# A change to a kernel

A Trainium2 kernel in raw Bass. Each change is traced through the code before it is run; then its result is given, and at the end why.

## The inputs

From the reference program:

~~~python
kernel_name = 'mk_vit_tower_d2_tok_img1024_r4_8de3d7'
~~~

The reference program's inputs, by name, type and shape:

~~~text
x: float32 [128, 3, 128, 128]
L0_tok_pixel_masks: float32 [4, 1, 168, 168]
L0_tok_conv_w: float32 [256, 3, 14, 14]
L0_tok_class_emb: float32 [256]
L0_tok_la_ln_q_g: float32 [256]
L0_tok_la_ln_q_b: float32 [256]
L0_tok_la_wq: float32 [256, 256]
L0_tok_la_ln_kv_g: float32 [256]
L0_tok_la_ln_kv_b: float32 [256]
L0_tok_la_wkv: float32 [256, 512]
L0_tok_la_proj_w: float32 [256, 256]
L0_tok_la_proj_b: float32 [256]
L0_tok_ga_ln_q_g: float32 [256]
L0_tok_ga_ln_q_b: float32 [256]
L0_tok_ga_wq: float32 [256, 256]
L0_tok_ga_ln_kv_g: float32 [256]
L0_tok_ga_ln_kv_b: float32 [256]
L0_tok_ga_wkv: float32 [256, 512]
L0_tok_ga_proj_w: float32 [256, 256]
L0_tok_ga_proj_b: float32 [256]
L0_tok_mod_w: float32 [256, 256]
L0_tok_mod_b: float32 [256]
L0_attn_Wq: float32 [256, 256]
L0_attn_bq: float32 [256]
L0_attn_Wk: float32 [256, 256]
L0_attn_bk: float32 [256]
L0_attn_Wv: float32 [256, 256]
L0_attn_bv: float32 [256]
L0_attn_Wo: float32 [256, 256]
L0_ffn_router_w: float32 [256, 8]
L0_ffn_w1: float32 [8, 256, 1024]
L0_ffn_b1: float32 [8, 1024]
L0_ffn_w2: float32 [8, 1024, 256]
L0_ffn_b2: float32 [8, 256]
L0_ffn_gamma: float32 [8, 256]
L0_ffn_beta: float32 [8, 256]
L1_attn_Wqkv: float32 [768, 256]
L1_attn_Wout: float32 [256, 256]
L1_ffn_base_W: float32 [256, 256]
L1_ffn_base_b: float32 [256]
L1_ffn_shared_A: float32 [16, 256]
L1_ffn_shared_B: float32 [256, 16]
L1_ffn_routed_A: float32 [6, 16, 256]
L1_ffn_routed_B: float32 [6, 256, 16]
L1_ffn_router_W: float32 [6, 256]
L1_ffn_router_b: float32 [6]
~~~

## The kernel

This version passes the check below. Parts that the changes do not touch are left out, as marked.

~~~python
from contextlib import ExitStack
import concourse.bass as bass
from concourse import mybir
ALU = mybir.AluOpType
ACT = mybir.ActivationFunctionType
AX = mybir.AxisListType.X
F32 = mybir.dt.float32
F32R = mybir.dt.float32r
U32 = mybir.dt.uint32
P = 128
C = 256
CH = C // P
# ... lines 13 to 21 left out
E, FF = 8, 1024
FC = FF // P
BT = 2
NB = T // BT
BW = BT * P
PIECES = 8
# ... lines 28 to 36 left out
def vision_tower(nc, d, out):
    ctx = ExitStack()
    with ctx:
        def sb(name, shape, dt=F32, scope=None):
            return (scope or ctx).enter_context(nc.sbuf_tensor(name, shape, dt))
        sems = {}
        def sem(name):
            if name not in sems:
                sems[name] = ctx.enter_context(nc.semaphore(name))
            return sems[name]
# ... lines 47 to 51 left out
        iota = sb("iota", [P, 8])
# ... lines 53 to 66 left out
        wkv_raw = sb("wkv_raw", [P, CH, 2 * C], F32, tok)
        wkv_hi = sb("wkv_hi", [P, CH, 2 * C], F32R, tok)
        wkv_lo = sb("wkv_lo", [P, CH, 2 * C], F32R, tok)
        xraw = sb("xraw", [P, NP, KC, P], F32, tok)
        x_hi = sb("x_hi", [P, NP, KC * P], F32R, tok)
        x_lo = sb("x_lo", [P, NP, KC * P], F32R, tok)
        pe_sb = sb("pe_sb", [P, NP * C], F32, tok)
        xn = sb("xn", [P, NP * C], F32, tok)
        xg_hi = sb("xg_hi", [P, 2, C], F32R, tok)
        xg_lo = sb("xg_lo", [P, 2, C], F32R, tok)
        kv_sb = sb("kv_sb", [P, NP + 1, 2 * C], F32, tok)
        prod = sb("prod", [P, (NP + 1) * C], F32, tok)
        vprod = sb("vprod", [P, (NP + 1) * C], F32, tok)
        red = sb("red", [P, C], F32, tok)
        redn = sb("redn", [P, C], F32, tok)
        red_sum = sb("red_sum", [P, C], F32, tok)
        redT = sb("redT", [P, C], F32, tok)
        q_sb = sb("q_sb", [P, C], F32, tok)
        g_q = red_sum
        sc = sb("sc", [P, (NP + 1) * H8], F32, tok)
        smax = sb("smax", [P, H8], F32, tok)
        pr = sb("pr", [P, NP * H8], F32, tok)
        den = sb("den", [P, H8], F32, tok)
        rden = sb("rden", [P, H8], F32, tok)
        attn = sb("attn", [P, (NP + 1) * H8], F32, tok)
        agg = sb("agg", [P, C], F32, tok)
        aggT = sb("aggT", [P, C], F32, tok)
        local = sb("local", [P, NW * C], F32, tok)
        w_q = sb("w_q", [P, CH, C], F32, tok)
        w_proj = sb("w_proj", [P, CH, C], F32, tok)
        w_mod = sb("w_mod", [P, CH, C], F32, tok)
        w_gq = sb("w_gq", [P, CH, C], F32, tok)
        w_gkv = sb("w_gkv", [P, CH, 2 * C], F32, tok)
        w_gproj = sb("w_gproj", [P, CH, C], F32, tok)
        vecs = sb("vecs", [P, 2 * len(VECS)], F32, tok)
        rows = sb("rows", [P, len(ROWS) * C], F32, tok)
        localT = sb("localT", [P, 2, C], F32, tok)
        gnT = wc_raw[:, 0:2, :]
        tok.close()
        w_raw = sb("w_raw", [P, 4 * CH * FF])
        w1raw = [w_raw[:, i * CH * FF:(i + 1) * CH * FF] for i in range(2)]
        w2raw = [w_raw[:, (2 + i) * CH * FF:(3 + i) * CH * FF] for i in range(2)]
        s_slot = [w_raw[:, 2 * C + i * T * C:2 * C + (i + 1) * T * C] for i in range(3)]
        a_w = [sb(f"a_w{i}", [P, CH, QKV]) for i in range(2)]
        a_wo = [sb(f"a_wo{i}", [P, CH, C]) for i in range(2)]
        att = ExitStack()
        a_bias = sb("a_bias", [64, QKV], F32, att)
        bias_r = sb("bias_r", [64, QKV], F32R, att)
        a_xn = sb("a_xn", [P, 2, C], F32, att)
        a_xT = sb("a_xT", [P, 2, C], F32, att)
        a_qkv = sb("a_qkv", [P, T, QKV], F32, att)
        a_s = sb("a_s", [P, T * T * H16], F32, att)
        a_prod = sb("a_prod", [P, 4, T * C], F32, att)
        g_kv = a_prod[:, 0:2, :].rearrange("p a b -> p (a b)")[:, 0:NW * 2 * C]\
            .rearrange("p (n c) -> p n c", n=NW)
        a_p = sb("a_p", [P, T * T * H16], F32, att)
        a_max = sb("a_max", [P, T * H16], F32, att)
        a_den = sb("a_den", [P, T * H16], F32, att)
        a_rden = sb("a_rden", [P, T * H16], F32, att)
        a_o = sb("a_o", [P, T * C], F32, att)
# ... lines 127 to 136 stand in the diff
        xT_lo = sb("xT_lo", [P, CH, T * P], F32R, moe)
        gel = sb("gel", [P, 2, BW], F32, moe)
        hid_hi = sb("hid_hi", [P, FC, BW], F32R, moe)
        hid_lo = sb("hid_lo", [P, FC, BW], F32R, moe)
        b1 = [sb(f"b1_{i}", [P, FC], F32, moe) for i in range(2)]
        b2 = [sb(f"b2_{i}", [P, C], F32, moe) for i in range(2)]
        gam = [sb(f"gam{i}", [P, C], F32, moe) for i in range(2)]
        beta = sb("beta", [E, C], F32, moe)
        w_rt = sb("w_rt", [P, CH, E], F32, moe)
        lg = sb("lg", [P, T, E], F32, moe)
        top = sb("top", [P, T, 8], F32, moe)
        topi = sb("topi", [P, T, 8], U32, moe)
        topf = sb("topf", [P, T, 2], F32, moe)
        tw = sb("tw", [P, T, 2], F32, moe)
        te = sb("te", [P, T, 2], F32, moe)
        tsum = sb("tsum", [P, T], F32, moe)
        trec = sb("trec", [P, T], F32, moe)
        hot = sb("hot", [P, 2, T, E], F32, moe)
        gates = sb("gates", [P, T, E], F32, moe)
        gat_e = sb("gat_e", [P, E * T], F32, moe)
        gT = sb("gT", [E, T, P], F32, moe)
        xb = sb("xb", [P, BT * C], F32, moe)
        res = sb("res", [P, BT * C], F32, moe)
        nr = sb("nr", [P, 2, BT * C], F32, moe)
        gm = sb("gm", [P, BT * C], F32, moe)
        bst = sb("bst", [P, BT, 6], F32, moe)
        bmv = sb("bmv", [P, BT, 2], F32, moe)
# ... lines 164 to 169 stand in the diff
        z_b = sb("z_b", [LOW, C], F32, lora)
        z_base = sb("z_base", [P, CH, C], F32, lora)
        z_rows = sb("z_rows", [P, C + E6], F32, lora)
        z_xn = sb("z_xn", [P, 2, C], F32, lora)
        z_xT = sb("z_xT", [P, T, C], F32, lora)
        z = sb("z", [P, T, ZW], F32, lora)
        z_s = sb("z_s", [P, T, LOW], F32, lora)
        z_l = sb("z_l", [P, T, E6], F32, lora)
        z_max = sb("z_max", [P, T], F32, lora)
        z_p = sb("z_p", [P, T, E6], F32, lora)
        z_g = sb("z_g", [P, T, 8], F32, lora)
        z_top = sb("z_top", [P, T, 8], F32, lora)
        z_topi = sb("z_topi", [P, T, 8], U32, lora)
        z_topf = sb("z_topf", [P, T, 2], F32, lora)
        z_tw = sb("z_tw", [P, T, 2], F32, lora)
        z_sum = sb("z_sum", [P, T], F32, lora)
        z_rec = sb("z_rec", [P, T], F32, lora)
        z_hot = sb("z_hot", [P, 2, T, E6], F32, lora)
        z_sw = sb("z_sw", [P, T, E6], F32, lora)
        z_sT = sb("z_sT", [P, 2, P], F32, lora)
        z_o = sb("z_o", [P, T, C], F32, lora)
        lora.close()
        block = ctx.enter_context(nc.Block())
        def phase(eng, n):
            eng.drain().then_inc(sem("phase_ended"), 1)
            eng.wait_ge(sem("phase_ended"), 5 * n)
        def mm3(pe, dst, a, b, start, stop):
            pe.matmul(dst, a[0], b[0], start=start, stop=False)
            pe.matmul(dst, a[0], b[1], start=False, stop=False)
            return pe.matmul(dst, a[1], b[0], start=False, stop=stop)
        def mm_rows(pe, dst, aT, w, a, b):
            for c in range(CH):
                last = pe.matmul(dst, aT[:, c * P:(c + 1) * P], w[:, c, a:b], start=(c == 0), stop=(c == CH - 1))
            return last
        def turn(pe, dst, src):
            for c in range(CH):
                last = pe.transpose(dst[:, c * P:(c + 1) * P], src[:, c * P:(c + 1) * P], ident[:, :])
            return last
        class Chain:
            def __init__(self, eng, name):
                self.eng, self.sem, self.n = eng, sem(name), 0
            def __call__(self, ins):
                ins.then_inc(self.sem, 1)
                self.n += 1
                self.eng.wait_ge(self.sem, self.n)
        SET = {"class": 1, "attention 0": 2, "experts": 1, "attention 1": 0, "low rank": 1}
        BEFORE = {"class": 0, "attention 0": 0, "experts": 1, "attention 1": NW, "low rank": 2}
        BATCHES = [("class", 0, NW), ("attention 0", 0, NW - 1), ("class", NW, T), ("attention 0", NW - 1, NW), ("attention 0", NW, T),
                   ("experts", 0, T), ("attention 1", 0, T), ("low rank", 0, T)]
        def batch_of(which, part):
            n = [i for i, b in enumerate(BATCHES) if b[0] == which][part]
            return (NW + n,) + BATCHES[n][1:] + (SET[which],)
        def inverse_std(pool, n, a=0, b=T, i=0):
            pool.wait_ge(sem("var_made"), n + 1)
            pool.tensor_tensor(rstd[i][:, a:b], veps[i][:, a:b], mhalf[:, a:b], ALU.pow).then_inc(sem("rstd_made"), 1)
        def shift_of(dve, n, a=0, b=T, i=0):
            dve.wait_ge(sem("rstd_made"), n + 1)
            dve.scalar_tensor_tensor(out=nmr[i][:, a:b], in0=mv[i][:, a:b, 0], scalar=-1.0, in1=rstd[i][:, a:b],
                                     op0=ALU.mult, op1=ALU.mult).then_inc(sem("nmr_made"), 1)
        def tile_stats(dve, which, t, src):
# ... lines 230 to 234 left out
        def add_eps(dve, which, part):
            n, a, b, i = batch_of(which, part)
            dve.wait_ge(sem(f"aggr_made{i}"), T * BEFORE[which] + b)
            dve.tensor_scalar(veps[i][:, a:b], mv[i][:, a:b, 1], 1e-5, None, ALU.add).then_inc(sem("var_made"), 1)
        def end_stats(dve, which, part=0):
            add_eps(dve, which, part)
            shift_of(dve, *batch_of(which, part))
        def normalized_scales(act, which, part=0):
            act.wait_ge(sem("nmr_made"), batch_of(which, part)[0] + 1)
# ... lines 244 to 453 left out
        def token_out(dve, n, b=1):
# ... lines 455 to 457 left out
            tile_stats(dve, "attention 0", n, h_at(n))
# ... lines 459 to 521 left out
        def round_dve(dve, n, first, last):
# ... lines 523 to 529 left out
            for k in range(NP):
# ... lines 531 to 533 left out
                if not last and k == 5:
                    shift_of(dve, n + 1)
# ... lines 536 to 616 left out
        def act_end(act):
# ... lines 618 to 626 left out
                    act.wait_ge(sem("q_done"), NW + 1)
                    act.activation(g_q[:, :], bank(4), ACT.Copy, scale=C ** -0.5).then_inc(sem("q_made"), 1)
                if s >= 2:
                    copy_gkv(act, s - 1)
                if s == 2:
                    exponent(act, NW - 1)
                if s == 6:
                    copy_aggT(act, NW - 1)
            copy_gkv(act, NW - 1)
            normalized_scales(act, "attention 0", 0)
            norm_x(act, 0, 0)
            norm_x(act, 0, 1)
            for t in range(NW):
                copy_xT(act, 0, t)
                if t == 0:
                    normalized_scales(act, "class", 1)
                    norm_g(act, NW)
                if t + 2 == NW - 1:
                    normalized_scales(act, "attention 0", 1)
                if t + 2 < NW:
                    norm_x(act, 0, t + 2)
                if t:
                    copy_qkv(act, 0, t - 1)
                if t == 1:
                    affine_g(act, NW)
                if t == 2:
                    copy_gkv(act, NW)
                if t == 3:
                    exponent(act, NW)
                if t == 6:
                    copy_aggT(act, NW)
            copy_qkv(act, 0, NW - 1)
            normalized_scales(act, "attention 0", 2)
            norm_x(act, 0, NW)
            copy_xT(act, 0, NW)
            copy_qkv(act, 0, NW)
        def pool_end(pool):
            inverse_std(pool, *batch_of("class", 0))
            inverse_std(pool, *batch_of("attention 0", 0))
            value_prod(pool, NW - 1)
            inverse_std(pool, *batch_of("class", 1))
            pool_scores(pool, 0, 0, 2)
            inverse_std(pool, *batch_of("attention 0", 1))
            value_prod(pool, NW)
            pool_scores(pool, 0, 2, 5)
            inverse_std(pool, *batch_of("attention 0", 2))
            pool_scores(pool, 0, 5, T)
        def dve_end(dve, link):
            add_eps(dve, "class", 0)
            copy_localT(dve, NW - 2)
            shift_of(dve, *batch_of("class", 0))
            score(dve, NW - 1)
            token_out(dve, NW - 2)
            add_eps(dve, "attention 0", 0)
            weigh(dve, NW - 1)
            shift_of(dve, *batch_of("attention 0", 0))
            split_bias(dve)
            aggregate(dve, NW - 1)
            add_local(dve, NW - 1)
            local_stats(dve, NW - 1)
# ... lines 687 to 699 stand in the diff
            dve_scores(dve, link, 0, 3)
            dve.wait_ge(sem("cls_bias"), 1)
            dve.wait_ge(sem("proj_done"), NW + 1)
            dve.tensor_tensor(h_at(NW), bank(7), redT[:, :], ALU.add).then_inc(sem("patch_made"), 1)
            dve.wait_ge(sem("patch_made"), NW + 1)
            tile_stats(dve, "attention 0", NW, h_at(NW))
            add_eps(dve, "attention 0", 2)
            dve_scores(dve, link, 0, 4)
            shift_of(dve, *batch_of("attention 0", 2))
            for t in range(5, T + 1):
                dve_scores(dve, link, 0, t)
        ENDS = {"qkv_made": 2 * T, "s_made": 2, "exp_made": 2, "p_made": 2}
        HALF = T // 2
        VALUES_ON_POOL = (0, 2, 5, 8)
        SUMS_ON_DVE = (1, 3, 6, 9)
        def seen(layer, name, count):
            return count + layer * ENDS.get(name, T)
        def keys(layer, t):
            return T if layer == 0 else t + 1
        def score_jobs(layer, t):
            jobs = [("row", t + 1, t % 3 == 2 if layer == 0 else t % 2 == 1)]
            if layer == 0 and t:
                jobs.append(("column", t, True))
            return jobs
        def pool_jobs(layer):
            return [(t, kind, n) for t in range(T) for kind, n, pooled in score_jobs(layer, t) if pooled]
        def of_query(x, t, n):
            return x[:, t * T * H16:(t * T + n) * H16]
        def score_products(eng, kind, t, n, slot):
            first, second = (C, 0) if kind == "row" else (0, C)
            return eng.tensor_tensor(slot[:, 0:n * C].rearrange("p (s c) -> p s c", s=n), a_qkv[:, 0:n, first:first + C],
                                     a_qkv[:, t, second:second + C].unsqueeze(1).broadcast_to([P, n, C]), ALU.mult)
        def score_place(kind, t, n):
            s4 = a_s[:, :].rearrange("p (t s h) -> p t s h", t=T, s=T)
            return s4[:, t, 0:n, :] if kind == "row" else s4[:, 0:n, t, :]
        def value_products(eng, layer, t, slot):
            n = keys(layer, t)
            return eng.tensor_tensor(slot[:, 0:n * C].rearrange("p (s h d) -> p s h d", s=n, d=D16),
                                     a_qkv[:, 0:n, 2 * C:3 * C].rearrange("p s (h d) -> p s h d", d=D16),
                                     of_query(a_p, t, n).rearrange("p (s h) -> p s h", s=n).unsqueeze(3)
                                     .broadcast_to([P, n, H16, D16]), ALU.mult)
        VALUES_ON_DVE = [t for t in range(T) if t not in VALUES_ON_POOL]
        def value_slot(t):
            if t in VALUES_ON_POOL:
                return a_prod[:, 2 + VALUES_ON_POOL.index(t) % 2, :]
            return a_prod[:, VALUES_ON_DVE.index(t) % 2, :]
        def wait_value_slot(eng, layer, t):
            mine = VALUES_ON_POOL if t in VALUES_ON_POOL else VALUES_ON_DVE
            i = mine.index(t)
            if i >= 2:
                eng.wait_ge(sem("a_o_turned"), seen(layer, "o_turned", mine[i - 2] + 1))
        def pool_scores(pool, layer, first, last):
            before = len(pool_jobs(0)) * layer
            for i, (t, kind, n) in enumerate(pool_jobs(layer)):
                if first <= t < last:
                    pool.wait_ge(sem("a_qkv_made"), seen(layer, "qkv_made", 2 * t + 1))
                    if i >= 2:
                        pool.wait_ge(sem("a_pool_prod_used"), before + i - 1)
                    score_products(pool, kind, t, n, s_slot[1 + i % 2]).then_inc(sem("a_pool_prod_made"), 1)
        def pool_attention(pool, layer):
            if layer == 1:
                inverse_std(pool, *batch_of("attention 1", 0))
                pool_scores(pool, layer, 0, T)
            for t in VALUES_ON_POOL:
                if t in (VALUES_ON_POOL[0], VALUES_ON_POOL[2]):
# ... lines 765 to 770 stand in the diff
                pe.wait_ge(sem("ones_made"), 5)
                pe.wait_ge(sem("bias_split"), 2)
            turn_x(pe, layer, 0)
        def turn_x(pe, layer, t):
            pe.wait_ge(sem("a_xn_made"), seen(layer, "xn_made", t + 1))
            if t >= 2:
                pe.wait_ge(sem("a_xT_made"), seen(layer, "xT_made", t - 1))
            turn(pe, bank(t % 2), a_xn[:, t % 2, :]).then_inc(sem("a_turned"), 1)
        def project_tile(pe, layer, t, turn_next):
            if turn_next:
                turn_x(pe, layer, t + 1)
            pe.wait_ge(sem("a_xT_made"), seen(layer, "xT_made", t + 1))
            if t >= 2:
                pe.wait_ge(sem("a_qkv_made"), seen(layer, "qkv_made", 2 * (t - 1)))
            for dst, a, b in ((bank(2 + t % 2, 0, 2 * C), 0, 2 * C), (bank(4 + t % 2), 2 * C, 3 * C)):
                if layer == 0:
                    pe.matmul(dst, pick[:, :], bias_r[:, a:b], start=True, stop=False)
                for c in range(CH):
                    last = pe.matmul(dst, a_xT[:, t % 2, c * P:(c + 1) * P], a_w[layer][:, c, a:b],
                                     start=(layer == 1 and c == 0), stop=(c == CH - 1))
            last.then_inc(sem("a_qkv_done"), 1)
        def pe_attention(pe, layer):
            wo = a_wo[layer]
            def turn_o(t):
                if t >= 2:
                    pe.wait_ge(sem("a_oT_made"), seen(layer, "oT_made", t - 1))
                if t in SUMS_ON_DVE:
                    pe.wait_ge(sem("a_o_made"), len(SUMS_ON_DVE) * layer + SUMS_ON_DVE.index(t) + 1)
                    turn(pe, bank(t % 2), a_o[:, t * C:(t + 1) * C]).then_inc(sem("a_o_turned"), 1)
                    return
                if t in VALUES_ON_POOL:
                    pe.wait_ge(sem("a_pool_values_made"), len(VALUES_ON_POOL) * layer + VALUES_ON_POOL.index(t) + 1)
                else:
                    summed = [q for q in VALUES_ON_DVE if q not in SUMS_ON_DVE]
                    pe.wait_ge(sem("a_dve_values_made"), len(summed) * layer + summed.index(t) + 1)
                ns = keys(layer, t)
                for c in range(CH):
                    for k in range(ns):
                        last = pe.matmul(bank(t % 2, c * P, (c + 1) * P), value_slot(t)[:, k * C + c * P:k * C + (c + 1) * P],
                                         ident[:, :], start=(k == 0), stop=(k == ns - 1))
                last.then_inc(sem("a_o_turned"), 1)
            if layer == 1:
                pe_start_attention(pe, layer)
                for t in range(T):
                    project_tile(pe, layer, t, t + 1 < T)
            def project_o(t):
                pe.wait_ge(sem("a_oT_made"), seen(layer, "oT_made", t + 1))
                if t >= 2:
                    pe.wait_ge(sem("a_h_made"), seen(layer, "h_made", t - 1))
                mm_rows(pe, bank(6 + t % 2), a_oT[:, t % 2, :], wo, 0, C).then_inc(sem("a_o_done"), 1)
            for t in range(T):
                turn_o(t)
                if t:
                    project_o(t - 1)
            project_o(T - 1)
        def norm_x(act, layer, t):
            if t >= 2:
                act.wait_ge(sem("a_turned"), seen(layer, "turned", t - 1))
            normalize(act, a_xn[:, t % 2, :], h_at(t), t, SET[f"attention {layer}"]).then_inc(sem("a_xn_made"), 1)
        def copy_xT(act, layer, t):
            act.wait_ge(sem("a_turned"), seen(layer, "turned", t + 1))
            if t >= 2:
                act.wait_ge(sem("a_qkv_done"), seen(layer, "qkv_done", t - 1))
            act.activation(a_xT[:, t % 2, :], bank(t % 2), ACT.Copy).then_inc(sem("a_xT_made"), 1)
        def copy_qkv(act, layer, t):
            act.wait_ge(sem("a_qkv_done"), seen(layer, "qkv_done", t + 1))
            act.activation(a_qkv[:, t, 0:2 * C], bank(2 + t % 2, 0, 2 * C), ACT.Copy).then_inc(sem("a_qkv_made"), 1)
            act.activation(a_qkv[:, t, 2 * C:3 * C], bank(4 + t % 2), ACT.Copy).then_inc(sem("a_qkv_made"), 1)
        def act_attention(act, layer):
            if layer == 1:
                normalized_scales(act, "attention 1")
                norm_x(act, 1, 0)
                norm_x(act, 1, 1)
                for t in range(T):
                    copy_xT(act, 1, t)
                    if t + 2 < T:
                        norm_x(act, 1, t + 2)
                    if t:
                        copy_qkv(act, 1, t - 1)
                copy_qkv(act, 1, T - 1)
            for g in range(2):
                part = slice(g * HALF * T * H16, (g + 1) * HALF * T * H16)
                act.wait_ge(sem("a_s_made"), seen(layer, "s_made", g + 1))
                act.activation(a_p[:, part], a_s[:, part], ACT.Exp, scale=D16 ** -0.5).then_inc(sem("a_exp_made"), 1)
            for t in range(T):
                act.wait_ge(sem("a_o_turned"), seen(layer, "o_turned", t + 1))
# ... lines 857 to 862 stand in the diff
            dve.wait_ge(sem("bias_split"), 1)
            dve.tensor_tensor(bias_r[32:64, :], a_bias[32:64, :], bias_r[32:64, :], ALU.subtract)\
               .then_inc(sem("bias_split"), 1)
        def clip(dve, link, layer, kind, t, n):
            if layer == 1:
                st = score_place(kind, t, n)
                link(dve.tensor_scalar(st, st, -40.0, 40.0, ALU.max, ALU.min))
        def add_up(dve, kind, t, n, slot):
            return dve.tensor_reduce(score_place(kind, t, n), slot[:, 0:n * C].rearrange(
                "p (s h d) -> p s h d", s=n, d=D16), AX, ALU.add)
        def dve_scores(dve, link, layer, t):
            if t < T:
                dve.wait_ge(sem("a_qkv_made"), seen(layer, "qkv_made", 2 * t + 1))
                for kind, n, on_pool in score_jobs(layer, t):
                    if not on_pool:
                        link(score_products(dve, kind, t, n, s_slot[0]))
                        link(add_up(dve, kind, t, n, s_slot[0]))
                        clip(dve, link, layer, kind, t, n)
            before = len(pool_jobs(0)) * layer
            for i, (at, kind, n) in enumerate(pool_jobs(layer)):
                if at == t - 1:
                    dve.wait_ge(sem("a_pool_prod_made"), before + i + 1)
                    add_up(dve, kind, at, n, s_slot[1 + i % 2]).then_inc(sem("a_pool_prod_used"), 1)
                    dve.wait_ge(sem("a_pool_prod_used"), before + i + 1)
                    clip(dve, link, layer, kind, at, n)
        def dve_attention(dve, layer, link):
            if layer == 1:
                end_stats(dve, "attention 1")
                link(dve.memset(a_s[:, :], NEG4))
                for t in range(T + 1):
                    dve_scores(dve, link, 1, t)
            s4 = a_s[:, :].rearrange("p (t s h) -> p t s h", t=T, s=T)
            p4 = a_p[:, :].rearrange("p (t s h) -> p t s h", t=T, s=T)
            if layer == 0:
                link(dve.memset(s4[:, 0, T - 1, :], NEG4))
                link(dve.memset(s4[:, T - 1, 0, :], NEG4))
            def half(x, g):
                return x[:, g * HALF * H16:(g + 1) * HALF * H16].rearrange("p (t h) -> p t h", t=HALF)
            def over_s(x, g):
                return half(x, g).unsqueeze(2).broadcast_to([P, HALF, T, H16])
            for g in range(2):
                s_g = s4[:, g * HALF:(g + 1) * HALF]
                link(dve.tensor_reduce(half(a_max, g), s_g.rearrange("p t s h -> p t h s"), AX, ALU.max))
                dve.tensor_tensor(s_g, s_g, over_s(a_max, g), ALU.subtract).then_inc(sem("a_s_made"), 1)
            for g in range(2):
                p_g = p4[:, g * HALF:(g + 1) * HALF]
                dve.wait_ge(sem("a_exp_made"), seen(layer, "exp_made", g + 1))
                link(dve.tensor_reduce(half(a_den, g), p_g.rearrange("p t s h -> p t h s"), AX, ALU.add))
                link(dve.reciprocal(half(a_rden, g), half(a_den, g)))
                dve.tensor_tensor(p_g, p_g, over_s(a_rden, g), ALU.mult).then_inc(sem("a_p_made"), 1)
            dve.wait_ge(sem("a_p_made"), seen(layer, "p_made", 2))
            added = 0
            for t in VALUES_ON_DVE:
                wait_value_slot(dve, layer, t)
                ins = value_products(dve, layer, t, value_slot(t))
                if t in SUMS_ON_DVE:
                    link(ins)
                    dve.tensor_reduce(a_o[:, t * C:(t + 1) * C],
                                      value_slot(t)[:, 0:keys(layer, t) * C].rearrange("p (s c) -> p c s", c=C), AX, ALU.add)\
                       .then_inc(sem("a_o_made"), 1)
# ... lines 923 to 942 left out
        def spread(dve, link, tf, w, hots, dst, n):
            for j in range(2):
                link(dve.tensor_tensor(hots[:, j], iota[:, 0:n].unsqueeze(1).broadcast_to([P, T, n]),
# ... lines 946 to 948 left out
        STEPS = 2 * NB * FC
        LAG = 2
        START = {"gelu_made": 2, "hid_made": 2, "down_made": FC, "res_made": 2, "gm_made": 2}
        def made(name, count):
            return count + START.get(name, 0)
        def where(j):
            par, r = divmod(j, NB * FC)
            b, fc = divmod(r, FC)
            return par, b, fc, par * NB + b
        def pe_experts(pe):
# ... lines 959 to 975 left out
                pe.wait_ge(sem("gates_made"), 1)
                if t:
                    pe.wait_ge(sem("gT_made"), t)
                pe.transpose(bank(6, 0, P)[0:E, :], gates[:, t, :], ident[:, :]).then_inc(sem("g_turned"), 1)
            def times_beta(t):
                pe.wait_ge(sem("gT_made"), t + 1)
                if t:
                    pe.wait_ge(sem("beta_added"), t)
                pe.matmul(bank(7), gT[:, t, :], beta[:, :], start=True, stop=True).then_inc(sem("beta_done"), 1)
            def up(ep, j):
                par, b, fc, blk = where(j)
                if b == 0 and fc == 0:
                    pe.wait_ge(sem("w_lo_made"), PIECES * (2 * ep + par + 1))
                pe.wait_ge(sem("gelu_made"), made("gelu_made", STEPS * ep + j - 1))
                for c in range(CH):
                    at = c * FF + fc * P
                    last = mm3(pe, bank(fc % 2), (w1_hi[par][:, at:at + P], w1_lo[par][:, at:at + P]),
                               (xT_hi[:, c, b * BW:(b + 1) * BW], xT_lo[:, c, b * BW:(b + 1) * BW]), c == 0, c == CH - 1)
                last.then_inc(sem("up_done"), 1)
            def down(ep, j):
                par, b, fc, blk = where(j)
                pe.wait_ge(sem("hid_made"), made("hid_made", STEPS * ep + j + 1))
                if fc == 0:
                    pe.wait_ge(sem("res_made"), made("res_made", 2 * NB * ep + blk - 1))
                for u in range(BT):
                    last = mm3(pe, pair[1 + blk % 2][:, u, 0:C],
                               (hid_hi[:, fc, u * P:(u + 1) * P], hid_lo[:, fc, u * P:(u + 1) * P]),
                               (w2_hi[par][:, fc * C:(fc + 1) * C], w2_lo[par][:, fc * C:(fc + 1) * C]),
                               fc == 0, fc == FC - 1)
                last.then_inc(sem("down_made"), 1)
            def experts(ep):
                for j in range(STEPS):
                    par, b, fc, blk = where(j)
                    up(ep, j)
                    if j >= LAG:
                        down(ep, j - LAG)
                    if ep == 0 and par == 0 and 3 <= fc < 3 + 2 * BT:
                        (turn_gates if fc % 2 else times_beta)(BT * b + (fc - 3) // 2)
                for j in range(STEPS - LAG, STEPS):
                    down(ep, j)
            for ep in range(E // 2):
                experts(ep)
        def load_expert(sp, e):
            rows_of = slice(e * P, (e + 1) * P)
            sp.dma_start(w1raw[e % 2][:, :], d["w1"][rows_of, :]).then_inc(sem(f"w_loaded{e % 2}"), 16)
            sp.dma_start(w2raw[e % 2][:, :], d["w2"][rows_of, :]).then_inc(sem(f"w_loaded{e % 2}"), 16)
        def load_vectors(sp, e):
            par = e % 2
            sp.dma_start(b1[par][:, :], d["b1"][:, e * FC:(e + 1) * FC]).then_inc(sem(f"v_loaded{par}"), 16)
            for dst, name in ((b2, "b2"), (gam, "gamma")):
                sp.dma_start(dst[par][:, :], d[name][:, e * C:(e + 1) * C].broadcast_to([P, C]))\
                  .then_inc(sem(f"v_loaded{par}"), 16)
        def piece(j):
            r = j % (NB * FC)
            return r // 4 if r % 4 == 2 and r // 4 < PIECES else None
        def weight_piece(par, i):
            n = CH * FF * 2 // PIECES
            a = (i % 4) * n
            return [x[par][:, a:a + n] for x in ((w1raw, w1_hi, w1_lo) if i < 4 else (w2raw, w2_hi, w2_lo))]
        def split_w_hi(act, ep, par, i):
# ... lines 1036 to 1047 stand in the diff
            act.sem_inc(sem("gelu_made"), START["gelu_made"])
            normalized_scales(act, "experts")
            def norm(t):
                normalize(act, x2[:, t * C:(t + 1) * C], h_at(t), t, 1).then_inc(sem("x2_made"), 1)
            norm(0)
            norm(1)
            for t in range(T):
                if t + 2 < T:
# ... lines 1056 to 1065 stand in the diff
            def experts(ep, end):
                for j in range(STEPS):
                    par, b, fc, blk = where(j)
                    g = STEPS * ep + j
                    if b == 0 and fc == 0:
                        act.wait_ge(sem(f"v_loaded{par}"), 48 * (ep + 1))
                    act.wait_ge(sem("hid_made"), made("hid_made", g - 1))
                    act.wait_ge(sem("up_done"), g + 1)
                    act.activation(gel[:, fc % 2, :], bank(fc % 2), ACT.Gelu,
                                   bias=b1[par][:, fc:fc + 1]).then_inc(sem("gelu_made"), 1)
                    if ep == 0 and par == 0 and fc in (3, 5):
                        copy_gT(BT * b + (fc - 3) // 2)
                    if piece(j) is not None and not (end and par == 1):
                        split_w_hi(act, ep + par, 1 - par, piece(j))
            for ep in range(E // 2):
                experts(ep, ep == E // 2 - 1)
# ... lines 1082 to 1089 stand in the diff
                if b == 0:
                    pool.wait_ge(sem(f"v_loaded{par}"), 48 * (ep + 1))
                pool.wait_ge(sem("res_made"), made("res_made", 2 * NB * ep + blk))
                pool.tensor_tensor(xb[:, :].rearrange("p (u c) -> p u c", u=BT),
                                   x2[:, b * BT * C:(b + 1) * BT * C].rearrange("p (u c) -> p u c", u=BT),
                                   b2[par][:, :].unsqueeze(1).broadcast_to([P, BT, C]), ALU.add)\
                    .then_inc(sem("xb_made"), 1)
            def block_scale(ep, blk):
                pool.wait_ge(sem("bvar_made"), 2 * NB * ep + blk + 1)
                pool.tensor_tensor(brs[:, :], bve[:, :], mhalf[:, 0:BT], ALU.pow).then_inc(sem("brstd_made"), 1)
            def block_output(ep, blk):
                par, b = divmod(blk, NB)
                n = 2 * NB * ep + blk
                pool.wait_ge(sem("nr_made"), BT * (n + 1))
                pool.tensor_tensor(gm[:, :].rearrange("p (u c) -> p u c", u=BT),
                                   nr[:, blk % 2, :].rearrange("p (u c) -> p u c", u=BT),
                                   gam[par][:, :].unsqueeze(1).broadcast_to([P, BT, C]), ALU.mult)\
                    .then_inc(sem("gm_made"), 1)
                pool.wait_ge(sem("gm_made"), made("gm_made", n + 1))
                if ep == 0 and par == 0:
                    pool.wait_ge(sem("beta_added"), BT * (b + 1))
                pool.tensor_tensor(h_at(BT * b, BT), h_at(BT * b, BT), gm[:, :], ALU.add).then_inc(sem("y_added"), 1)
                pool.wait_ge(sem("y_added"), n + 1)
            def experts(ep, end):
                for blk in range(2 * NB):
                    par = blk // NB
                    todo = [piece(j) for j in range(blk * FC, (blk + 1) * FC) if piece(j) is not None]
                    if end and par == 1:
                        todo = []
                    if blk == 0:
                        block_input(ep, 0)
                    else:
                        block_scale(ep, blk - 1)
                        block_input(ep, blk)
                        block_output(ep, blk - 1)
                    for i in todo:
                        split_w_lo(pool, ep + par, 1 - par, i)
                block_scale(ep, 2 * NB - 1)
                block_output(ep, 2 * NB - 1)
            for ep in range(E // 2):
                experts(ep, ep == E // 2 - 1)
        def dve_experts(dve):
            link = Chain(dve, "moe_link")
            end_stats(dve, "experts")
            for name in ("hid_made", "res_made", "down_made"):
                dve.sem_inc(sem(name), START[name])
            for t in range(T):
                dve.wait_ge(sem("x2T_made"), t + 1)
                src = x2T[:, t, :].rearrange("p (c b) -> p c b", c=CH)
                at = slice(t * P, (t + 1) * P)
                dve.tensor_copy(xT_hi[:, :, at], src).then_inc(sem("xT_split"), 1)
                dve.wait_ge(sem("xT_split"), 2 * t + 1)
                dve.tensor_tensor(xT_lo[:, :, at], src, xT_hi[:, :, at], ALU.subtract).then_inc(sem("xT_split"), 1)
                dve.wait_ge(sem("lg_done"), t + 1)
                dve.tensor_copy(lg[:, t, :], bank(2 + t % 2, 0, E)).then_inc(sem("lg_made"), 1)
            dve.wait_ge(sem("lg_made"), T)
            top_two(dve, link, lg, top, topi, topf, T)
            dve.tensor_tensor(tw[:, :, :], top[:, :, 0:2], top[:, :, 0:1].broadcast_to([P, T, 2]), ALU.subtract)\
               .then_inc(sem("tw_made"), 1)
            dve.wait_ge(sem("te_made"), 1)
            link(dve.tensor_reduce(tsum[:, :], te[:, :, :], AX, ALU.add))
            link(dve.reciprocal(trec[:, :], tsum[:, :]))
            link(dve.tensor_tensor(tw[:, :, :], te[:, :, :], trec[:, :].unsqueeze(2).broadcast_to([P, T, 2]), ALU.mult))
# ... lines 1153 to 1155 left out
            def split_hidden(ep, j):
                par, b, fc, blk = where(j)
                g = STEPS * ep + j
                dve.wait_ge(sem("down_made"), made("down_made", g + 1 - FC))
                dve.wait_ge(sem("gelu_made"), made("gelu_made", g + 1))
# ... lines 1161 to 1164 left out
            def block_stats(ep, blk):
                n = 2 * NB * ep + blk
                dve.wait_ge(sem("xb_made"), n + 1)
                dve.wait_ge(sem("down_made"), made("down_made", FC * (n + 1)))
                dve.tensor_tensor(res[:, :].rearrange("p (u c) -> p u c", u=BT), pair[1 + blk % 2][:, :, 0:C],
                                  xb[:, :].rearrange("p (u c) -> p u c", u=BT), ALU.add).then_inc(sem("res_made"), 1)
                dve.wait_ge(sem("res_made"), made("res_made", n + 1))
# ... lines 1172 to 1179 left out
            def block_normalize(ep, blk):
                par, b = divmod(blk, NB)
                n = 2 * NB * ep + blk
# ... lines 1183 to 1186 left out
                dve.wait_ge(sem("gm_made"), made("gm_made", n - 1))
# ... lines 1188 to 1195 left out
            def finished(b):
                dve.wait_ge(sem("y_added"), NB * (E - 1) + b + 1)
                for t in range(BT * b, BT * b + BT):
                    tile_stats(dve, "attention 1", t, h_at(t))
            def experts(ep):
# ... lines 1201 to 1211 left out
                block_stats(ep, 2 * NB - 1)
                block_normalize(ep, 2 * NB - 1)
                if ep == E // 2 - 1:
                    for b in (NB - 2, NB - 1):
# ... lines 1216 to 1300 left out
        def _(sp):
# ... lines 1302 to 1330 left out
            for e in range(2, E):
                sp.wait_ge(sem("w_lo_made"), PIECES * (e - 1))
                load_expert(sp, e)
                sp.wait_ge(sem("y_added"), NB * (e - 1))
# ... lines 1335 to 1346 left out
        def _(pool):
# ... lines 1348 to 1353 left out
            pool.iota(iota[:, :], pattern=[[1, 8]], base=0, channel_multiplier=0,
# ... lines 1355 to 1374 left out
            inverse_std(pool, *batch_of("low rank", 0))
# ... lines 1376 to 1429 left out
        def _(dve):
# ... lines 1431 to 1452 left out
            shift_of(dve, 0)
# ... lines 1454 to 1472 left out
def kernel(**inputs):
# ... lines 1474 to 1482 left out
    arrays = {
# ... lines 1484 to 1496 left out
        "w1": a["L0_ffn_w1"].reshape(E, CH, P, FF).transpose(0, 2, 1, 3).reshape(E * P, CH * FF),
        "w2": a["L0_ffn_w2"].reshape(E, FC, P, C).transpose(0, 2, 1, 3).reshape(E * P, FC * C),
        "b1": a["L0_ffn_b1"].reshape(E * FC, P).T,
# ... lines 1500 to 1514 left out
~~~

## The check

Each version is built for the chip and then run in the instruction-level simulator with its race detector on. The run must end, and the outputs must be finite and agree with the reference within bounds. A version can fail by a data race, a semaphore race, a deadlock, NaN or inf, wrong values, a read of memory that it has not written, or a refusal by the build. The simulator fills memory that was never written with NaN and refuses most reads of bytes that still belong to an earlier tile. The race detector takes semaphore waits and drains, with what follows from them, as order. Queue order serves between TensorE's matmuls and transposes, except in the row-tile case below; on another engine it does not order a compute instruction's write after an earlier compute instruction's read, whatever the distance. It also counts as data races, when nothing orders them, two engines on one PSUM bank and 32-partition quadrant, reads included; two matmuls from different row tiles of one tiling mode into one bank and quadrant; and two Pool instructions in which different Q7 cores both read or both write the same 16 partitions, the cores being counted from each operand's start partition. A wait on an engine's compute instruction covers its earlier compute instructions. Most reads of SBUF or PSUM bytes last written under another tensor's name are refused, padding included.

## Change 1, to the kernel above

~~~diff
--- before.py
+++ after.py
@@ -127,10 +127,7 @@
         a_oT = sb("a_oT", [P, 2, C], F32, att)
         att.close()
         moe = ExitStack()
-        w1_hi = [sb(f"w1_hi{i}", [P, CH * FF], F32R, moe) for i in range(2)]
-        w1_lo = [sb(f"w1_lo{i}", [P, CH * FF], F32R, moe) for i in range(2)]
-        w2_hi = [sb(f"w2_hi{i}", [P, FC * C], F32R, moe) for i in range(2)]
-        w2_lo = [sb(f"w2_lo{i}", [P, FC * C], F32R, moe) for i in range(2)]
+        split_w = [sb("split_w1", [P, 4, CH * FF], F32R, moe)]
         x2 = sb("x2", [P, T * C], F32, moe)
         x2T = sb("x2T", [P, T, C], F32, moe)
         xT_hi = sb("xT_hi", [P, CH, T * P], F32R, moe)
@@ -164,6 +161,8 @@
         bve = sb("bve", [P, BT], F32, moe)
         brs = sb("brs", [P, BT], F32, moe)
         bsc = sb("bsc", [P, BT], F32, moe)
+        split_w.insert(0, sb("split_w0", [P, 4, CH * FF], F32R, moe))
+        w1_hi, w1_lo, w2_hi, w2_lo = ([split_w[i][:, j, :] for i in range(2)] for j in range(4))
         moe.close()
         lora = ExitStack()
         z_w = sb("z_w", [P, CH, ZW], F32, lora)
@@ -687,13 +686,13 @@
             add_eps(dve, "class", 1)
             shift_of(dve, *batch_of("class", 1))
             copy_localT(dve, NW - 1, 6)
-            for t in range(2):
-                dve_scores(dve, link, 0, t)
+            dve_scores(dve, link, 0, 0)
             token_out(dve, NW - 1, 7)
             add_eps(dve, "attention 0", 1)
             dve.tensor_tensor(redT[:, :], rows[:, 2 * C:3 * C], rows[:, 3 * C:4 * C], ALU.add).then_inc(sem("cls_bias"), 1)
+            dve_scores(dve, link, 0, 1)
+            shift_of(dve, *batch_of("attention 0", 1))
             score(dve, NW)
-            shift_of(dve, *batch_of("attention 0", 1))
             weigh(dve, NW)
             dve_scores(dve, link, 0, 2)
             aggregate(dve, NW)
@@ -765,6 +764,9 @@
                     pool.wait_ge(sem("a_p_made"), seen(layer, "p_made", 1 + t // HALF))
                 wait_value_slot(pool, layer, t)
                 value_products(pool, layer, t, value_slot(t)).then_inc(sem("a_pool_values_made"), 1)
+            if layer == 0:
+                for i in range(PIECES):
+                    split_w_lo(pool, 0, 0, i)
         def pe_start_attention(pe, layer):
             if layer == 0:
                 pe.wait_ge(sem("a_w_loaded"), 80)
@@ -857,6 +859,8 @@
                 if t >= 2:
                     act.wait_ge(sem("a_o_done"), seen(layer, "o_done", t - 1))
                 act.activation(a_oT[:, t % 2, :], bank(t % 2), ACT.Copy).then_inc(sem("a_oT_made"), 1)
+                if layer == 0 and t < PIECES:
+                    split_w_hi(act, 0, 0, t)
         def split_bias(dve):
             dve.wait_ge(sem("a_w_loaded"), 80)
             dve.tensor_copy(bias_r[:, :], a_bias[:, :]).then_inc(sem("bias_split"), 1)
@@ -1036,12 +1040,13 @@
             raw, hi, _ = weight_piece(par, i)
             if i == 0:
                 act.wait_ge(sem(f"w_loaded{par}"), 32 * (ep + 1))
-                act.wait_ge(sem("down_made"), made("down_made", NB * FC * (2 * ep + par - 1) if not isinstance(ep, int) or 2 * ep + par > 1 else 0))
+                if 2 * ep + par > 1:
+                    act.wait_ge(sem("down_made"), made("down_made", NB * FC * (2 * ep + par - 1)))
             act.activation(hi, raw, ACT.Copy).then_inc(sem("w_hi_made"), 1)
         def split_w_lo(pool, ep, par, i):
             raw, hi, lo = weight_piece(par, i)
-            if i == 0:
-                pool.wait_ge(sem("down_made"), made("down_made", NB * FC * (2 * ep + par - 1) if not isinstance(ep, int) or 2 * ep + par > 1 else 0))
+            if i == 0 and 2 * ep + par > 1:
+                pool.wait_ge(sem("down_made"), made("down_made", NB * FC * (2 * ep + par - 1)))
             pool.wait_ge(sem("w_hi_made"), PIECES * (2 * ep + par) + i + 1)
             pool.tensor_tensor(lo, raw, hi, ALU.subtract).then_inc(sem("w_lo_made"), 1)
         def act_experts(act):
@@ -1056,10 +1061,10 @@
                     norm(t + 2)
                 act.wait_ge(sem("x2_turned"), t + 1)
                 act.activation(x2T[:, t, :], bank(t % 2), ACT.Copy).then_inc(sem("x2T_made"), 1)
-            for i in range(PIECES):
-                split_w_hi(act, 0, 0, i)
             act.wait_ge(sem("tw_made"), 1)
             act.activation(te[:, :, :], tw[:, :, :], ACT.Exp).then_inc(sem("te_made"), 1)
+            act.wait_ge(sem("te_made"), 1)
+            act.activation(te[:, 0, :], te[:, 0, :], ACT.Gelu).then_inc(sem("table_loaded"), 1)
             def copy_gT(t):
                 act.wait_ge(sem("g_turned"), t + 1)
                 act.activation(gT[:, t, :], bank(6, 0, P)[0:E, :], ACT.Copy).then_inc(sem("gT_made"), 1)
@@ -1082,8 +1087,6 @@
         def pool_experts(pool):
             inverse_std(pool, *batch_of("experts", 0))
             pool.sem_inc(sem("gm_made"), START["gm_made"])
-            for i in range(PIECES):
-                split_w_lo(pool, 0, 0, i)
             pool.wait_ge(sem("x2_made"), T)
             def block_input(ep, blk):
                 par, b = divmod(blk, NB)
~~~

### Trace

Step 1. The hunks, in order.
(a) The four F32R weight lists become two [P, 4, CH*FF] tensors. split_w1 opens the moe scope and split_w0 ends it, with w1_hi, w1_lo, w2_hi and w2_lo as slices.
(b) dve_end: dve_scores t=1 moves behind cls_bias, and shift_of("attention 0", 1) moves ahead of score(NW).
(c) pool_attention, layer 0: eight split_w_lo calls at the end.
(d) act_attention, layer 0: split_w_hi(act, 0, 0, t) for t < 8.
(e) split_w_hi and split_w_lo: the down_made wait is dropped for the first expert.
(f) act_experts: the split loop goes. After te's Exp come a wait on te_made and an in-place Gelu on te[:, 0, :] that increments table_loaded.
(g) pool_experts: the split loop goes.

Step 2. Hunk (a): does split_w0 overlap attention buffers still live when hunk (d) writes it? The lists VALUES_ON_POOL and SUMS_ON_DVE reach 9, and `a_qkv` takes three C per tile, so T=10 and QKV=768.
The att scope per partition: 3072 + 3072 + 2048 + 2048 + 30720 + 6400 + 40960 + 6400 + 3*640 + 10240 + 2048 = 108928 bytes.
The moe scope before split_w0: split_w1 32768; x2, x2T, xT_hi and xT_lo 40960; gel 2048; hid_hi and hid_lo 16384; b1 64; b2 and gam 4096; beta 1024; w_rt 64; lg, top, topi 960; topf, tw, te 240; tsum and trec 80; hot 640; gates and gat_e 640; gT 5120; xb, res, nr, gm 10240; the small ones about 88. The sum is about 115416.
Both scopes begin at the same place, so split_w0 begins about 6.4 KB beyond a_oT. The attention buffers are clear of it. The scope's total is unchanged, since the same eight 8 KB blocks are only rearranged.

Step 3. Slices: `split_w[i][:, j, :]` is [P, 2048]. FC*C is also 2048, so the w2 indexing `fc * C:(fc + 1) * C` fits. weight_piece has n = 2*1024*2/8 = 512, and i = 0..3 covers w1 and 4..7 covers w2. For par=0 the writer is split_w0, under one name, before up() reads it behind `sem("w_lo_made"), PIECES * (2 * ep + par + 1)` = 8.

Step 4. Could split_w0 overlap a token buffer still being read? ACT reaches split_w_hi(0) only after a_o_turned >= 1. That follows PE turn_o(0), which waits for Pool's values, which wait for a_p_made from DVE after all of dve_end. Pool's value_prod and ACT's token work come earlier on their own queues, with their results consumed on that path. No printed token reader remains open.

Step 5. Hunk (b): is there a circular wait? shift_of("attention 0", 1) needs rstd from Pool. Pool first runs pool_scores(0, 0, 2). Jobs with t < 2: row at t=0 and t=1 are not pooled (t % 3 == 2 is false), so only the column at t=1, index 0, with no a_pool_prod_used wait. It needs a_qkv_made >= 3, which ACT gives in its t=2 trip with copy_qkv(0, 1). DVE's dve_scores(1) needs the same count.
ACT waits for score(NW) only in exponent(NW) at t == 3, later than that copy. normalized_scales("attention 0", 1) comes at t=6. add_eps precedes the shift, so var_made is there. The nmr_made order, class 1 as batch index 2 and then attention 0 part 1 as index 3, is kept. No cycle appears in the printed lines; PE's order is left out.

Step 6. Hunks (c), (d), (e): w_loaded0 >= 32 must come during attention 0. SP's issue of load_expert(0) is left out, so that stays open. The raw bytes share w_raw with s_slot[0..2] (floats 512 to 8191), whose use ends with dve_scores(T), before softmax, so an early load is possible.
Pool's split_w_lo(i) waits w_hi_made >= i+1. ACT emits piece i after its a_oT copy for tile i. Pool has by then issued all four value products, so PE is not held by Pool. The last piece, i=7, comes at t=7. The down_made wait had to go, because DVE adds its START of 8 only in dve_experts. For par=1, ep=0, 2*ep+par = 1 also has no wait, as before, and made("down_made", 0) = 8 is met by the start increment.
For par=1, what orders the writes to split_w1 against a_bias, a_qkv and the other att bytes? ACT's piece at j=2 comes after up_done and gelu work in the experts, which depend on x2T and DVE's expert work, hence after the attention's outputs. Closed on that dependency chain.

Step 7. Hunk (f). ACT: `act.activation(te[:, :, :], tw[:, :, :], ACT.Exp).then_inc(sem("te_made"), 1)`, then `act.wait_ge(sem("te_made"), 1)`, then `act.activation(te[:, 0, :], te[:, 0, :], ACT.Gelu).then_inc(sem("table_loaded"), 1)`. The name table_loaded suggests a warm-up of the Gelu table, but the output goes to te itself.
Who else reads te? DVE: `dve.wait_ge(sem("te_made"), 1)`, then `link(dve.tensor_reduce(tsum[:, :], te[:, :, :], AX, ALU.add))` and later `link(dve.tensor_tensor(tw[:, :, :], te[:, :, :], trec...` .
Does anything order the Gelu write against those reads? Both engines are released by the same te_made = 1, set by the Exp. No printed DVE line waits on table_loaded. ACT waits on no link semaphore (moe_link) before the Gelu. So ACT writes floats 0 and 1 of te on every partition while DVE may read them twice. The Trainium skill's architecture page says engines run in parallel and synchronise only through semaphores, and calls unsynced access to one memory a hazard. Nothing closes this.

Step 8. The values, should the write land first: te[:, 0, 0] is exp(0) = 1, and Gelu(1) is about 0.841, so tile 0's gate weights would shift. The reduce and the multiply could even see different te. That is the consequence of the race, not a separate earlier fault.

Step 9. Hunk (g): the block removed from Pool and ACT leaves w_lo_made totals intact: eight from attention, then eight per expert in order, so `PIECES * (2 * ep + par) + i + 1` still counts correctly.

Step 10. Weighing: the layout, reorder and early split hold on the printed lines. The SP load time is the only unseen item. The Gelu write to te against DVE's two reads is unordered on every schedule, so the race detector is expected to report it. Wrong tile 0 gates rank behind it. The forecast is a data race on te.

Verdict before the run: it fails with a data race (chance of passing: 4 in 100).

### Result

The version failed with a data race.

~~~text
RaceCondition: Single-core race (core 0)
WRITE(te) without proper synchronization with prior op READ(te) which is DVE instruction #718, but this WRITE is only synchronized with DVE instructions through #717.
Prior Instruction I-13325 : DVE TensorReduce wait:S[te_made]>=1 out=[dt.float32@tsum_set:[[10, 128], [1, 10]]] in=[dt.float32@te_set:[[20, 128], [2, 10], [1, 2]]] op=AluOpType.add axis=AxisListType.X  update:S[moe_link]++1
Current Instruction I-10656 : ACT Activation wait:S[te_made]>=1 out=[dt.float32@te_set:[[20, 128], [1, 2]]] in=[dt.float32@te_set:[[20, 128], [1, 2]], 0, 1, 0] func=ActivationFunctionType.Gelu  update:S[table_loaded]++1
~~~

## Trying a fix

Step 7 found this fault: the current write, ACT I-10656 (Gelu), and the prior read, DVE I-13325 (TensorReduce, #718), both wait only for te_made>=1; ACT is synchronized through #717. The Gelu needs another output; top's last two columns in tile 0 are dead after tw_made on printed lines.

~~~diff
--- before.py
+++ after.py
@@ -1065,5 +1065,5 @@
             act.activation(te[:, :, :], tw[:, :, :], ACT.Exp).then_inc(sem("te_made"), 1)
             act.wait_ge(sem("te_made"), 1)
-            act.activation(te[:, 0, :], te[:, 0, :], ACT.Gelu).then_inc(sem("table_loaded"), 1)
+            act.activation(top[:, 0, 6:8], te[:, 0, :], ACT.Gelu).then_inc(sem("table_loaded"), 1)
             def copy_gT(t):
                 act.wait_ge(sem("g_turned"), t + 1)
~~~

The Gelu now only reads te, which DVE also only reads, and te_made orders it after the Exp. ACT's wait for tw_made covers DVE's earlier work on top, so writing top[:, 0, 6:8] meets no open access unless a left-out line uses those columns later. Allocation and semaphore counts stay the same. The main risk is a second fault in the early weight split or the new layout, hidden by this race. Chance of passing: 82 in 100.

The patched version passed the check.

The run confirms that moving the Gelu's output off `te` closes the race, and that neither the early split nor the new layout hid a second fault in the simulator; the patched version was not run on a chip. It cures the fault and gives up no part of the change. It adds no wait. That `top[:, 0, 6:8]` is free rests partly on left-out lines, as the tries say. No other printed place needs mending.

## Why change 1 failed

The deciding rule comes from the Trainium skill's architecture page: engines run in parallel and synchronise only through semaphores, and unsynced access to one memory is a real hazard. The original kernel wrote `te` only once, before `te_made`, so the wait protected its readers. A chip is therefore exposed too: if the Gelu lands early, tile 0 can get wrong gate weights. How often that timing occurs was not run.

The trace in hindsight. The forecast was right, and step 7 decided it. The byte sums of step 2, 108928 and 115416, recount correctly.

Step 6 is false in "also has no wait, as before": the removed line waited for made("down_made", 0) = 8 when `2 * ep + par` was 1, and the new line does not wait. Step 1(e) leaves the same thing out, since it names only the first expert. Step 10 is false in "The SP load time is the only unseen item", since step 5 had left PE's order unseen as well. Step 9 draws `PIECES * (2 * ep + par) + i + 1` from the totals of `w_lo_made`, but `split_w_lo` waits for that count on `w_hi_made`; its conclusion holds, since that semaphore also keeps eight per expert in order.

Steps 5 and 6 left PE's order and SP's load of expert 0 open. The patched version keeps those hunks and passes, which settles both doubts for the simulator. The trace named no second separate fault, and the run showed none.

To carry over. When a change adds a dummy activation to load a table early, check that its output goes to bytes whose old values nobody still needs, and that every other access to those bytes, ACT's own included, is ordered before or after the write. A wait on the semaphore that already releases the readers does not order a second write after their reads.
